# A change to a kernel

A Trainium2 kernel in raw Bass. Each change is traced through the code before it is run; then its result is given, and at the end why.

## The inputs

From the reference program:

~~~python
kernel_name = 'mk_xattn_ffn_d1_seqx_r4_fa3e8d'
~~~

The reference program's inputs, by name, type and shape:

~~~text
x: float32 [8, 256, 512]
fside_S2_0: float32 [256]
ctx_2048: float32 [8, 256, 512]
L0_xattn_k: float32 [32, 512]
L0_ffn_gate_w: float32 [8, 512]
L0_ffn_shared_wg: float32 [704, 512]
L0_ffn_shared_wu: float32 [704, 512]
L0_ffn_shared_wd: float32 [512, 704]
L0_ffn_exp_wg: float32 [8, 352, 512]
L0_ffn_exp_wu: float32 [8, 352, 512]
L0_ffn_exp_wd: float32 [8, 512, 352]
~~~

## The kernel

This version passes the check below. Parts that the changes do not touch are left out, as marked.

~~~python
from contextlib import ExitStack
import concourse.bass as bass
from concourse import mybir
ALU = mybir.AluOpType
ACT = mybir.ActivationFunctionType
AX_X = mybir.AxisListType.X
F32 = mybir.dt.float32
F16 = mybir.dt.float16
I32 = mybir.dt.int32
U32 = mybir.dt.uint32
P = 128
B, S, L = 8, 256, 512
NH = 8
H = S // NH
LB = L // P
HG = 8
G = H // HG
RG = HG * NH
TG = B * RG
Q = TG // P
T = B * S
COLS = B * NH * NH
E = 8
FF = 352
FK = -(-FF // P)
SFF = 704
SM = -(-SFF // P)
HALF = SFF % P
SH_GU = LB * 2 * SFF
SH_W = SH_GU + SM * L
SH_PIECE = 1024
SH_PIECES = -(-SH_W // SH_PIECE)
EX_W = 2 * LB * FF + FK * L
EX_PARTS = 4
EX_PIECE = EX_W // EX_PARTS
TILES = 2 * T // P + E - 1
EROWS = T + P
TROWS = E * EROWS + P
RING = 4
EPS = 1e-5
ROUTE_SCALE = 2.5
WS = 256.0
SLOTS = -(-TILES // RING) * RING
CONST_W = 4 * P + 20 + SLOTS + Q + 1
KREV = L + P
def xattn_moe(nc, x, ctx, ctx_hidden, skip, krev, gate_w, shared_w, expert_w, consts, table0, zeros, out):
    scaled = nc.dram_tensor("scaled_filters", [H, KREV], F32).ap()
# ... lines 48 to 51 left out
    pair_rows = nc.dram_tensor("pair_rows", [TROWS, L], F32).ap()
    table = nc.dram_tensor("pair_table", [TROWS, 2], I32).ap()
    with ExitStack() as stack:
        def sb(name, shape, dt):
            return stack.enter_context(nc.sbuf_tensor(name, shape, dt))
        def sem(name):
            return stack.enter_context(nc.semaphore(name))
        ps = stack.enter_context(nc.psum_tensor("banks", [P, 8, 512], F32))
        arena = sb("arena", [P, E * EX_W], F32)
        place = [0]
        def carve(words):
            place[0] += words
            return arena[:, place[0] - words:place[0]]
        kv = [carve(LB * COLS) for _ in range(2)]
        kvh = [carve(LB * COLS // 2).bitcast(F16) for _ in range(2)]
# ... lines 67 to 90 left out
        skipped = hm
        hTh = sb("hTh", [P, SM, TG], F16)
        hTl = sb("hTl", [P, SM, TG], F16)
        stages = sb("stages", [P, 2 * EX_PIECE], F32)
        stage = [stages[:, 0:EX_PIECE], stages[:, EX_PIECE:2 * EX_PIECE],
                 x_tok[1].rearrange("p q l -> p (q l)")[:, 0:EX_PIECE], mixT[:, 0:EX_PIECE]]
        early = [e * EX_W + EX_W for e in range(3)]
        def raw_piece(e, c):
            if isinstance(e, int) and 1 <= e <= 2:
                return arena[:, early[e] + c * EX_PIECE:early[e] + (c + 1) * EX_PIECE]
            return stage[c]
        kept = [stages[:, 0:Q * L].rearrange("p (q l) -> p q l", q=Q)] * 2 + [ctx_tok, normed]
        con = sb("con", [P, CONST_W], F32)
        ident, block8, before, ones = (con[:, i * P:(i + 1) * P] for i in range(4))
# ... lines 105 to 163 left out
        stage_in = [sem(f"stage_in{i}") for i in range(RING)]
        early_in = [[sem(f"early_in{e}{c}") for c in range(EX_PARTS)] for e in range(1, 3)]
        init_done = sem("init_done")
        base_stored = sem("base_stored")
# ... lines 168 to 206 left out
        hm_done = sem("hm_done")
        hh_ready = sem("hh_ready")
        hl_ready = sem("hl_ready")
        down_ready = sem("down_ready")
        base_ready = sem("base_ready")
        piece_h = sem("piece_h")
        shared_l = sem("shared_l")
        piece_l = sem("piece_l")
        gate_split_h = sem("gate_split_h")
        gate_split_l = sem("gate_split_l")
        tiles_ready = sem("tiles_ready")
        dve_step = sem("dve_step")
        pool_passed = sem("pool_passed")
        r_gu = sem("r_gu")
        r_silu = sem("r_silu")
        r_hm = sem("r_hm")
        r_xT = sem("r_xT")
        r_xh = sem("r_xh")
        r_xl = sem("r_xl")
        r_hT = sem("r_hT")
        r_hh = sem("r_hh")
        r_hl = sem("r_hl")
        r_down = sem("r_down")
        r_y = sem("r_y")
        bank = [ps[:, i, :] for i in range(8)]
        GATE, UP = bank[4], bank[5]
        def turns_of(name, g):
            if name == "prep":
                for q in range(Q):
                    yield tokT_done, Q * g + q + 1
                for q in range(Q):
                    yield skip_done, Q * g + q + 1
            elif name == "out":
                for q in range(Q):
                    yield x1_done, Q * g + q + 1
            elif name == "xf":
                for q in range(Q):
                    yield xfl_ready, Q * g + q + 1
                yield score_ready, g + 1
            elif name == "rank":
                yield rank_used, g + 1
        turn_order = [("prep", 0)]
        for g in range(G):
            turn_order += [("out", g - 1), ("xf", g - 1)] if g > 0 else []
            turn_order += [("rank", g - 1)] if 0 < g < G - 1 else []
            turn_order += [("prep", g + 1)] if g < G - 1 else []
        turn_order += [("out", G - 1), ("rank", G - 2), ("xf", G - 1), ("rank", G - 1)]
        turn_read = [t for name, g in turn_order for t in turns_of(name, g)]
        def turn_bank(name, g, k):
            n = sum(len(list(turns_of(*w))) for w in turn_order[:turn_order.index((name, g))])
            return bank[6 + (n + k) % 2]
        def backwards(v):
            return bass.AP(v.tensor, v.offset + L - 1, [v.ap[0], [-1, L]])
        def heads(v):
            return v.rearrange("p (a r) -> p a r", r=RG)
        def shared_width(i):
            return min(SH_PIECE, SH_W - i * SH_PIECE) if isinstance(i, int) else SH_PIECE
        def shared_piece(i, down, gate_up):
            down_pieces = d_n // SH_PIECE
            if isinstance(i, int) and i < down_pieces:
                return down[:, i * SH_PIECE:(i + 1) * SH_PIECE]
            return gate_up[:, bass.ds((i - down_pieces) * SH_PIECE, shared_width(i))]
        def half_tile(m):
            return isinstance(m, int) and m == 0
        def pieces_after(m):
            first = EX_PARTS * 2 + 3 * (m - 1)
            return [divmod(i, EX_PARTS) for i in range(first, min(first + 3, EX_PARTS * 5)) if m > 0]
        block = stack.enter_context(nc.Block())
        @block.sync
        def _(sp):
            def load_filter(s, par):
                sp.dma_start(filt_raw[par], filters[bass.ds(s, 1), :, :].rearrange("o p l -> (o p) l")
                             ).then_inc(filt_in[par], 16)
            def next_filter(s, par):
                sp.wait_ge(fl_ready, s - 1)
                load_filter(s, par)
            def load_rows(dst, src, done):
                for b2 in range(2):
                    sp.dma_start(dst[b2 * RG:(b2 + 1) * RG, :, :],
                                 src.rearrange("(q t) r l -> t r q l", t=2)[b2]).then_inc(done, 16)
            def load_context(g):
                sp.wait_ge(skip_done, Q * g)
                load_rows(ctx_tok, ctx_rows[g], ctx_in[g])
            def load_hidden(g):
                sp.dma_start(cT[g % 2], ctx_hidden[g]).then_inc(cT_in[g], 16)
            def store(dst, src, done):
                for b2 in range(2):
                    sp.dma_start(dst.rearrange("(q t) r l -> t r q l", t=2)[b2],
                                 src[b2 * RG:(b2 + 1) * RG, :, :]).then_inc(done, 16)
            def load_shared(i, par):
                sp.dma_start(stage[par][:, 0:SH_PIECE], shared_w[:, bass.ds(i * SH_PIECE, SH_PIECE)]
                             ).then_inc(stage_in[par], 16)
            def next_shared(i, par):
                sp.wait_ge(shared_l, i - 1)
                load_shared(i, par)
            def load_piece(e, c):
                done = early_in[e - 1][c] if isinstance(e, int) and 1 <= e <= 2 else stage_in[c]
                sp.dma_start(raw_piece(e, c), expert_w[bass.ds(e, 1), :, c * EX_PIECE:(c + 1) * EX_PIECE]
                             .rearrange("e p n -> (e p) n")).then_inc(done, 16)
            def load_expert(e):
                before = 0 if isinstance(e, int) and e == 3 else e - 1
                for c in range(EX_PARTS):
                    sp.wait_ge(piece_l, before * EX_PARTS + c + 1)
                    load_piece(e, c)
            load_rows(x_tok[0], x_rows[0], x_in[0])
            sp.dma_start(con[:], consts).then_inc(const_in, 16)
            sp.dma_start(filt_all, krev).then_inc(filt_all_in, 16)
            load_hidden(0)
            sp.dma_start(skip_col[:], skip).then_inc(small_in, 16)
            sp.dma_start(gate_raw[:], gate_w).then_inc(small_in, 16)
            load_rows(ctx_tok, ctx_rows[0], ctx_in[0])
            sp.wait_ge(filt_scaled, 1)
            sp.dma_start(scaled, filt_all).then_inc(filt_stored, 16)
            sp.wait_ge(filt_stored, 16)
            load_filter(0, 0)
            load_filter(1, 1)
            sp.wait_ge(ctx_in[0], 32)
            load_rows(x_tok[1], x_rows[1], x_in[1])
            load_shared(0, 0)
            load_shared(1, 1)
            sp.dma_start(table, table0).then_inc(init_done, 16)
            sp.dma_start(pair_rows[E * EROWS:TROWS, :], zeros).then_inc(init_done, 16)
            sp.dma_start(out[T:T + P, :], zeros).then_inc(init_done, 16)
            for g in range(G):
                s0 = g * HG
                next_filter(s0 + 2, 0)
                next_filter(s0 + 3, 1)
                if g == 0:
                    next_shared(2, 0)
                    load_hidden(1)
                elif g < G - 1:
                    if g >= 2:
                        sp.wait_ge(base_stored, 32 * (g - 1))
# ... lines 340 to 343 left out
                if g > 0:
                    if g == 1:
                        sp.wait_ge(shared_l, SH_PIECES)
                    elif g == 2:
                        sp.wait_ge(rows_sent, 16 * 2 * Q)
                    sp.wait_ge(xf_ready, Q * g)
# ... lines 350 to 354 left out
                if g == 0:
                    load_context(1)
                with sp.Fori(0, 2 if g < G - 1 else 1) as j:
                    for u in range(2):
                        next_filter(s0 + 6 + 2 * j + u, u)
# ... lines 360 to 369 left out
            sp.wait_ge(mix_done, H)
            for c in range(EX_PARTS):
                load_piece(1, c)
            sp.wait_ge(outT_ready, Q * G)
            load_piece(0, 3)
            for c in range(EX_PARTS):
                load_piece(2, c)
            load_expert(3)
            sp.wait_ge(base_ready, Q * (G - 1))
            store(out_rows[G - 2], x_tok[(G - 2) % 3], base_stored)
            with sp.Fori(4, E - 1) as e:
                load_expert(e)
            def load_tile(t, slot):
                r = sp.value_load(tile_row[0:1, bass.ds(t, 1)], min_val=0, max_val=TROWS - P)
                sp.dma_start(xg[slot], pair_rows[bass.ds(r, P), :]).then_inc(rows_in[slot], 16)
                sp.dma_start(ids[slot][:], table[bass.ds(r, P), :]).then_inc(ids_in[slot], 16)
# ... lines 386 to 393 left out
            store(out_rows[G - 1], x_tok[(G - 1) % 3], base_stored)
            with sp.Fori(0, TILES // RING - 1) as j:
                for u in range(RING):
                    sp.wait_ge(added, 16 * (j * RING + u + 1))
                    load_tile(RING + j * RING + u, u)
            for t in range(TILES // RING * RING, TILES):
                sp.wait_ge(added, 16 * (t - RING + 1))
                load_tile(t, t % RING)
            sp.wait_ge(base_stored, 32 * G)
            sp.wait_ge(init_done, 48)
            sp.wait_ge(added, 16 * TILES)
        @block.gpsimd
        def _(pool):
            def outer(s, h, g, par):
                v = heads(vT[g % 2])[:, :, bass.ds(h * NH, NH)]
                c = heads(cT[g % 2])[:, :, bass.ds(h * NH, NH)]
                shape = [P, LB * B, NH, NH]
                nc.gpsimd.tensor_tensor(kv[par].rearrange("p (a i j) -> p a i j", i=NH, j=NH),
                                        v[:, :, :, None].to_broadcast(shape), c[:, :, None, :].to_broadcast(shape),
                                        ALU.mult).then_inc(kv_ready, 1)
            def inverse_root(n):
                pool.wait_ge(var_ready, n + 1)
                nc.gpsimd.tensor_tensor(rstd[:], var_eps[:], minus_half, ALU.pow).then_inc(rstd_ready, 1)
            def place(q, k):
                return bass.IndirectOffsetOnAxis(ap=row[:, q, k:k + 1], axis=0)
            def send_rows(g):
                pool.wait_ge(pair_ready, g + 1)
                if g < G - 1:
                    pool.wait_ge(rows_kept, 16 * (g + 1))
                for q in range(Q):
                    for k in range(2):
                        nc.gpsimd.indirect_dma_start(out=pair_rows, out_offset=place(q, k), in_=kept[g][:, q, :],
                                                     in_offset=None).then_inc(rows_sent, 16)
            def send_pads():
                for e in range(E):
                    behind = bass.IndirectOffsetOnAxis(ap=pad_row[:, e:e + 1], axis=0)
                    nc.gpsimd.indirect_dma_start(out=pair_rows, out_offset=behind, in_=normed[:, 0, :],
                                                 in_offset=None).then_inc(pads_sent, 16)
            def send_pairs():
                for q in range(Q):
                    for k in range(2):
                        nc.gpsimd.indirect_dma_start(out=table, out_offset=place(q, k), in_=pair[:, q, k, :],
                                                     in_offset=None).then_inc(pairs_stored, 16)
            def filter_low(s, par):
                pool.wait_ge(fh_ready, s + 1)
                nc.gpsimd.tensor_tensor(fl[par], backwards(filt_raw[par]), fh[par], ALU.subtract).then_inc(fl_ready, 1)
            def piece(i, par):
                width = shared_width(i)
                pool.wait_ge(piece_h, i + 1)
                nc.gpsimd.tensor_tensor(shared_piece(i, d_l, gu_l), stage[par][:, 0:width], shared_piece(i, d_h, gu_h),
                                        ALU.subtract).then_inc(shared_l, 1)
# ... lines 445 to 453 left out
            for g in range(G):
                s0 = g * HG
                pool.wait_ge(kvl_ready, s0 + 1)
                outer(s0 + 2, 2, g, 0)
                inverse_root(2 * g if g > 0 else 1)
                filter_low(s0 + 2, 0)
                if g == 0:
# ... lines 461 to 464 left out
                if g == 0:
                    piece(2, 0)
                elif g >= 2:
                    send_pairs()
                with pool.Fori(0, 2) as j:
                    for u in range(2):
                        pool.wait_ge(kvl_ready, s0 + 3 + 2 * j + u)
# ... lines 472 to 484 left out
                if g == 0:
                    piece(7, 1)
                    piece(8, 0)
                    pool.wait_ge(init_done, 48)
                elif g < G - 1:
                    send_rows(g - 1)
            inverse_root(2 * G - 1)
# ... lines 492 to 496 left out
            def add_tile(t, slot):
                pool.wait_ge(r_y, t + 1)
                if not isinstance(t, int) or t > 0:
                    pool.wait_ge(added, 16 * t)
                pool.sem_inc(pool_passed, 1)
                pool.wait_ge(base_stored, 32 * G)
                nc.gpsimd.indirect_dma_start(
                    out=out, out_offset=bass.IndirectOffsetOnAxis(ap=ids[slot][:, 0:1], axis=0),
                    in_=yg[slot], in_offset=None, compute_op=ALU.add).then_inc(added, 16)
            add_tile(0, 0)
            with pool.Fori(0, (TILES - 3) // RING) as j:
                for u in range(1, RING + 1):
                    add_tile(RING * j + u, u % RING)
            for t in range(TILES - 2, TILES):
                add_tile(t, t % RING)
        @block.tensor
        def _(pe):
            turn = [0]
            def take():
                k = turn[0]
                turn[0] += 1
                if k >= 2:
                    pe.wait_ge(*turn_read[k - 2])
                return bank[6 + k % 2]
            def split_products(dst, w, x, n, first=0, end=None):
                for k in range(first, end or n):
                    (wh, wl), (xh, xl) = w(k), x(k)
                    nc.tensor.matmul(dst, wh, xh, start=(k == 0), stop=False)
                    nc.tensor.matmul(dst, wh, xl, start=False, stop=False)
                    last = nc.tensor.matmul(dst, wl, xh, start=False, stop=(k == n - 1))
                return last
            def convolve(s, par, first=False):
                pe.wait_ge(kvl_ready, s + 1)
                pe.wait_ge(fl_ready, s + 1)
                for n in range(LB):
                    if not first:
                        pe.wait_ge(prod_done, LB * s - LB + 1 + n)
                    last = split_products(
                        bank[n],
                        lambda m: (fh[par][:, (n - m) * P:(n - m + 1) * P], fl[par][:, (n - m) * P:(n - m + 1) * P]),
                        lambda m: (kvh[par][:, m * COLS:(m + 1) * COLS], kvl[par][:, m * COLS:(m + 1) * COLS]), n + 1)
                    last.then_inc(conv_ready, 1)
            def transpose_tile(dst, src, done):
                for lb in range(LB):
                    last = nc.tensor.transpose(dst[:, lb * P:(lb + 1) * P], src(lb), ident)
                last.then_inc(done, 1)
            def prepare(g):
                for q in range(Q):
                    t = take()
                    pe.wait_ge(v_ready, Q * g + q + 1)
                    transpose_tile(t, lambda lb: normed[:, q, lb * P:(lb + 1) * P], tokT_ready)
            def skip_sum(g, q):
                t = take()
                pe.wait_ge(skip_ready, Q * g + q + 1)
                nc.tensor.matmul(t, block8, skipped[:], start=True, stop=True).then_inc(skipsum_ready, 1)
            def mix_out(g):
                pe.wait_ge(mix_done, HG * (g + 1))
                for q in range(Q):
                    transpose_tile(take(), lambda lb: mixT[:, lb * TG + q * P:lb * TG + (q + 1) * P], outT_ready)
            def normed_out(g, q):
                t = take()
                pe.wait_ge(xf_ready, Q * g + q + 1)
                transpose_tile(t, lambda lb: normed[:, q, lb * P:(lb + 1) * P], xfT_ready)
            def logits(g):
                t = take()
                pe.wait_ge(xfl_ready, Q * (g + 1))
                pe.wait_ge(gate_split_l, 1)
                for q in range(Q):
                    last = split_products(
                        t[:, q * E:(q + 1) * E],
                        lambda lb: (xfh[:, lb, q * P:(q + 1) * P], xfl[:, lb, q * P:(q + 1) * P]),
                        lambda lb: (gate_h[:, lb * E:(lb + 1) * E], gate_l[:, lb * E:(lb + 1) * E]), LB)
                last.then_inc(logit_ready, 1)
            def ranks(g):
                t = take()
                pe.wait_ge(picked_ready, g + 1)
                for q in range(Q + 1):
                    for k in range(q):
                        last = nc.tensor.matmul(t[:, q * E:(q + 1) * E], ones, picked[:, k, :],
                                                start=(k == 0), stop=(k == Q - 1))
                    if q < Q:
                        nc.tensor.matmul(t[:, q * E:(q + 1) * E], before, picked[:, q, :], start=(q == 0), stop=True)
                last.then_inc(rank_ready, 1)
            def gate_up(g, m, banks=(GATE, UP), ahead=0):
                pe.wait_ge(hm_done, SM * g + m + 1 - ahead)
                if g > 0:
                    pe.wait_ge(base_ready, Q * g)
                for half, dst in enumerate(banks[0:1] if half_tile(m) else banks):
                    def weights(lb):
                        c = bass.ds(lb * 2 * SFF + half * (SFF - HALF) + m * P, P)
                        return gu_h[:, c], gu_l[:, c]
                    last = split_products(dst, weights, lambda lb: (xfh[:, lb, :], xfl[:, lb, :]), LB)
                last.then_inc(gu_ready, 1)
            def down(g, q):
                if q >= 2:
                    pe.wait_ge(base_ready, Q * g + q - 1)
                rows = [slice(0, HALF if half_tile(k) else P) for k in range(SM)]
                terms = (bank[4 + q % 2],
                         lambda k: (hTh[rows[k], k, q * P:(q + 1) * P], hTl[rows[k], k, q * P:(q + 1) * P]),
                         lambda k: (d_h[rows[k], k * L:(k + 1) * L], d_l[rows[k], k * L:(k + 1) * L]), SM)
                if q == 0:
                    pe.wait_ge(hm_done, SM * (g + 1) + (1 if g < G - 1 else 0))
                    pe.wait_ge(hl_ready, SM * (g + 1) - 1)
                    split_products(*terms, end=SM - 1)
                    pe.wait_ge(hl_ready, SM * (g + 1))
                    last = split_products(*terms, first=SM - 1)
                else:
                    last = split_products(*terms)
                last.then_inc(down_ready, 1)
            pe.wait_ge(const_in, 16)
            prepare(0)
            skip_sum(0, 0)
            skip_sum(0, 1)
            for g in range(G):
                s0 = g * HG
                convolve(s0, 0, first=(g == 0))
                if g == 1:
                    for q in range(Q):
# ... lines 615 to 620 left out
                if g > 0:
                    normed_out(g - 1, 0)
                    normed_out(g - 1, 1)
                else:
                    skip_sum(0, 2)
                    skip_sum(0, 3)
                convolve(s0 + 2, 0)
                if g > 0:
# ... lines 629 to 631 left out
                    gate_up(g - 1, 0)
                else:
                    prepare(1)
                convolve(s0 + 3, 1)
                if g > 0:
                    gate_up(g - 1, 1)
                with pe.Fori(0, 2) as j:
                    for u in range(2):
                        convolve(s0 + 4 + 2 * j + u, u)
# ... lines 641 to 664 left out
            def weights_of(t):
                return pe.value_load(tile_w[0:1, bass.ds(t, 1)], min_val=0, max_val=(E - 1) * 2 * EX_W)
            def need_of(t):
                return pe.value_load(tile_need[0:1, t:t + 1], min_val=EX_PARTS, max_val=E * EX_PARTS)
            pe.wait_ge(prod_done, LB * H)
            pairs_of_banks = ((GATE, UP), (bank[0], bank[1]))
            gate_up(G - 1, 0)
            ranks(G - 1)
            with pe.Fori(0, (SM - 2) // 2) as j:
                for u in range(2):
                    gate_up(G - 1, 1 + 2 * j + u, pairs_of_banks[(1 + u) % 2], 1)
            gate_up(G - 1, SM - 1, pairs_of_banks[(SM - 1) % 2], 1)
            def tile_in(t, slot, n):
                pe.wait_ge(rows_in[slot], 16 * n)
                transpose_tile(bank[2], lambda lb: xg[slot][:, lb * P:(lb + 1) * P], r_xT)
# ... lines 680 to 686 left out
            def tile_gate_up(t, par, w):
                pe.wait_ge(r_xl, t + 1)
                for half in range(2):
                    last = split_products(
                        bank[half][:, 0:FF],
                        lambda lb: (xgh[par][:, lb * P:(lb + 1) * P], xgl[par][:, lb * P:(lb + 1) * P]),
                        lambda lb: (experts[:, bass.ds(w + (half * LB + lb) * FF, FF)],
                                    experts[:, bass.ds(w + EX_W + (half * LB + lb) * FF, FF)]), LB)
                last.then_inc(r_gu, 1)
            def tile_hidden(t):
                pe.wait_ge(r_hm, t + 1)
                for k in range(FK):
                    c = min(k * P, FF - P)
                    last = nc.tensor.transpose(bank[3][:, k * P:(k + 1) * P], hm[:, c:c + P], ident)
                last.then_inc(r_hT, 1)
            def tile_down(t, w):
                pe.wait_ge(r_hl, t + 1)
                if not isinstance(t, int) or t > 0:
                    pe.wait_ge(r_y, t)
                last = split_products(
                    bank[4],
                    lambda k: (hgh[:, k * P:(k + 1) * P], hgl[:, k * P:(k + 1) * P]),
                    lambda k: (experts[:, bass.ds(w + 2 * LB * FF + k * L, L)],
                               experts[:, bass.ds(w + EX_W + 2 * LB * FF + k * L, L)]), FK)
                last.then_inc(r_down, 1)
# ... lines 712 to 715 left out
            for t in range(1, RING + 1):
# ... lines 717 to 723 left out
                tile_hidden(t)
            pe.wait_ge(piece_l, E * EX_PARTS)
            with pe.Fori(1, (TILES - 3) // RING) as j:
                for u in range(1, RING + 1):
                    t = RING * j + u
# ... lines 729 to 731 left out
                    tile_hidden(t)
            for t in range(TILES - 2, TILES):
                tile_gate_up(t, t % 2, weights_of(t))
                if t + 1 < TILES:
                    tile_in(t + 1, (t + 1) % RING, (t + 1) // RING + 1)
                tile_down(t - 1, weights_of(t - 1))
                tile_hidden(t)
            tile_down(TILES - 1, weights_of(TILES - 1))
        @block.scalar
        def _(act):
            def high_parts(s, par, n, reuse=True):
                act.wait_ge(filt_in[par], 16 * n)
                if reuse:
                    act.wait_ge(conv_ready, LB * s - LB)
                nc.scalar.activation(fh[par], backwards(filt_raw[par]), ACT.Copy).then_inc(fh_ready, 1)
                act.wait_ge(kv_ready, s + 1)
                nc.scalar.activation(kvh[par], kv[par], ACT.Copy).then_inc(kvh_ready, 1)
            def layer_norm(src, done):
                for q in range(Q):
                    nc.scalar.activation(normed[:, q, :], src[:, q, :], ACT.Identity, bias=shift[:, q:q + 1],
                                         scale=rstd[:, q:q + 1]).then_inc(done, 1)
            def values(g):
                act.wait_ge(v_shift_ready, g + 1)
                if g == 1:
                    act.wait_ge(skip_ready, Q)
                if g >= 2:
                    act.wait_ge(rows_kept, 16 * (g - 1))
                    act.wait_ge(xfT_ready, Q * (g - 1))
                layer_norm(x_tok[g % 3], v_ready)
            def turned(g):
                if g >= 2:
                    act.wait_ge(mix_done, HG * (g - 1))
                for q in range(Q):
                    act.wait_ge(tokT_ready, Q * g + q + 1)
                    nc.scalar.copy(vT[g % 2].rearrange("p (a t) -> p a t", a=LB)[:, :, q * P:(q + 1) * P],
                                   turn_bank("prep", g, q).rearrange("p (a t) -> p a t", a=LB)
                                   ).then_inc(tokT_done, 1)
            def feed_norm(g):
                act.wait_ge(shift_ready, g + 1)
                layer_norm(x_tok[g % 3], xf_ready)
            def normed_high(g, tiles=range(Q)):
                if g > 0:
                    act.wait_ge(gu_ready, SM * g)
                for q in tiles:
                    act.wait_ge(xfT_ready, Q * g + q + 1)
                    nc.scalar.copy(xfh[:, :, q * P:(q + 1) * P],
                                   turn_bank("xf", g, q).rearrange("p (a t) -> p a t", a=LB)).then_inc(xfh_ready, 1)
            def scores(g):
                act.wait_ge(logit_ready, g + 1)
                nc.scalar.activation(score[:], turn_bank("xf", g, Q)[:, 0:Q * E].rearrange("p (q e) -> p q e", e=E),
                                     ACT.Sigmoid, scale=1 / WS).then_inc(score_ready, 1)
            def gated(g, m, gate=GATE):
                act.wait_ge(gu_ready, SM * g + m + 1)
                p = slice(0, HALF if half_tile(m) else P)
                nc.scalar.activation(silu[p, :], gate[p, :], ACT.Silu, scale=1 / WS).then_inc(silu_ready, 1)
                act.wait_ge(hm_done, SM * g + m + 2)
                if g > 0:
                    act.wait_ge(down_ready, Q * g)
                nc.scalar.copy(hTh[p, bass.ds(m, 1), :].rearrange("p o t -> p (o t)"), hm[p, :]).then_inc(hh_ready, 1)
            def expert(e, *parts):
                for c in parts or range(EX_PARTS):
                    high = experts[:, e * (2 * EX_W) + c * EX_PIECE:e * (2 * EX_W) + (c + 1) * EX_PIECE]
                    if 2 <= e <= 3 and c == 0:
                        act.wait_ge(piece_l, EX_PARTS * e)
                    if e == 4 and c == 0:
                        act.wait_ge(rows_sent, 16 * 2 * Q * (G - 1))
                    if 1 <= e <= 2:
                        act.wait_ge(early_in[e - 1][c], 16)
                    else:
                        shared = len(range(c, SH_PIECES, 2)) if c < 2 else 0
                        act.wait_ge(stage_in[c], 16 * (shared + max(e - 1, 1)))
                    nc.scalar.activation(high, raw_piece(e, c), ACT.Copy, scale=WS).then_inc(piece_h, 1)
            def shared(i, par, n):
                act.wait_ge(stage_in[par], 16 * n)
                raw = stage[par][:, 0:shared_width(i)]
                nc.scalar.activation(shared_piece(i, d_h, gu_h), raw, ACT.Copy, scale=WS)
                nc.scalar.activation(raw, raw, ACT.Copy, scale=WS).then_inc(piece_h, 1)
            act.wait_ge(filt_all_in, 16)
            nc.scalar.activation(filt_all, filt_all, ACT.Copy, scale=WS).then_inc(filt_scaled, 1)
            act.wait_ge(small_in, 32)
            nc.scalar.activation(gate_h[:], gate_raw[:], ACT.Copy, scale=WS).then_inc(gate_split_h, 1)
            values(0)
            turned(0)
            high_parts(0, 0, 1, reuse=False)
            for g in range(G):
                s0 = g * HG
                high_parts(s0 + 1, 1, s0 // 2 + 1, reuse=(g > 0))
                if g == 0:
                    shared(0, 0, 1)
                high_parts(s0 + 2, 0, s0 // 2 + 2)
                if g == 0:
                    shared(1, 1, 1)
                else:
                    feed_norm(g - 1)
                    normed_high(g - 1, range(0, 2))
                high_parts(s0 + 3, 1, s0 // 2 + 2)
                if g == 0:
                    values(1)
                    turned(1)
                    shared(2, 0, 2)
                else:
                    normed_high(g - 1, range(2, Q))
                    scores(g - 1)
                    gated(g - 1, 0)
                with act.Fori(0, 2) as j:
                    for u in range(2):
                        if g == 0:
                            shared(3 + 2 * j + u, (1 + u) % 2, j + 2 + u)
                        high_parts(s0 + 4 + 2 * j + u, u, s0 // 2 + 3 + j)
                        if g > 0:
                            gated(g - 1, 1 + 2 * j + u)
                if g > 0:
                    gated(g - 1, SM - 1)
                if g < G - 1:
                    if g > 0:
                        values(g + 1)
                        turned(g + 1)
                    high_parts(s0 + HG, 0, s0 // 2 + HG // 2 + 1)
                if g == 0:
                    shared(7, 1, 4)
                    shared(8, 0, 5)
            act.wait_ge(mix_done, H)
            expert(0, 0, 1, 2)
            feed_norm(G - 1)
            normed_high(G - 1)
            expert(0, 3)
            expert(1, 0, 1)
            scores(G - 1)
            expert(1, 2, 3)
            gates = (GATE, bank[0])
            for m in range(SM):
                gated(G - 1, m, gates[m % 2])
                for e, c in pieces_after(m):
                    expert(e, c)
            def tile_high(t, par):
                act.wait_ge(r_xT, t + 1)
                nc.scalar.copy(xgh[par], bank[2]).then_inc(r_xh, 1)
            act.wait_ge(base_stored, 32 * (G - 1))
            for e in range(E - 3, E):
                if e == E - 2:
                    tile_high(0, 0)
                elif e == E - 1:
                    act.wait_ge(down_ready, Q * G)
                expert(e)
            def tile_silu(t):
                act.wait_ge(r_gu, t + 1)
                nc.scalar.activation(silu[:, 0:FF], bank[0][:, 0:FF], ACT.Silu, scale=1 / WS).then_inc(r_silu, 1)
            def tile_out(t, slot, n):
                act.wait_ge(ids_in[slot], 16 * n)
                act.wait_ge(r_down, t + 1)
                if not isinstance(t, int) or t >= RING:
                    act.wait_ge(added, 16 * (t - RING + 1))
                nc.scalar.activation(yg[slot], bank[4], ACT.Copy, scale=ids[slot][:, 1:2].bitcast(F32)
                                     ).then_inc(r_y, 1)
            def tile_hidden_high(t):
                act.wait_ge(r_hT, t + 1)
                nc.scalar.copy(hgh, bank[3][:, 0:FK * P]).then_inc(r_hh, 1)
            tile_silu(0)
            tile_high(1, 1)
            tile_hidden_high(0)
            for t in range(1, RING + 1):
                tile_silu(t)
                tile_high(t + 1, (t + 1) % 2)
                if t == 1:
                    act.wait_ge(base_stored, 32 * G)
                tile_out(t - 1, (t - 1) % RING, (t - 1) // RING + 1)
                tile_hidden_high(t)
            with act.Fori(1, (TILES - 3) // RING) as j:
                for u in range(1, RING + 1):
                    t = RING * j + u
                    tile_silu(t)
                    tile_high(t + 1, (u + 1) % 2)
                    tile_out(t - 1, u - 1, j + 1)
                    tile_hidden_high(t)
            for t in range(TILES - 2, TILES):
                tile_silu(t)
                if t + 1 < TILES:
                    tile_high(t + 1, (t + 1) % 2)
                tile_out(t - 1, (t - 1) % RING, (t - 1) // RING + 1)
                tile_hidden_high(t)
            tile_out(TILES - 1, (TILES - 1) % RING, (TILES - 1) // RING + 1)
        @block.vector
        def _(dve):
            steps = [0]
            def link(*ins):
                for i in ins:
                    i.then_inc(dve_step, 1)
                    steps[0] += 1
                dve.wait_ge(dve_step, steps[0])
            def low_parts(s, par):
                dve.wait_ge(kvh_ready, s + 1)
                nc.vector.tensor_tensor(kvl[par], kv[par], kvh[par], ALU.subtract).then_inc(kvl_ready, 1)
            def finish(s, h, g):
                products(s, h, g)
                total(s, h)
            def products(s, h, g):
                if not isinstance(s, int) or s > 0:
                    dve.wait_ge(mix_done, s)
                for n in range(LB):
                    dve.wait_ge(conv_ready, LB * s + n + 1)
                    c = heads(cT[g % 2])[:, n * B:(n + 1) * B, bass.ds(h * NH, NH)]
                    nc.vector.tensor_tensor(
                        prod[:, n * COLS:(n + 1) * COLS].rearrange("p (b i j) -> p b i j", i=NH, j=NH),
                        bank[n].rearrange("p (b i j) -> p b i j", i=NH, j=NH),
                        c[:, :, :, None].to_broadcast([P, B, NH, NH]), ALU.mult).then_inc(prod_done, 1)
            def total(s, h):
                dve.wait_ge(prod_done, LB * s + LB)
                nc.vector.tensor_reduce(heads(mixT)[:, :, bass.ds(h * NH, NH)],
                                        prod.rearrange("p (a i j) -> p a j i", i=NH, j=NH), AX_X, ALU.add
                                        ).then_inc(mix_done, 1)
            def moments(src):
                link(*[nc.vector.bn_stats(stats[:, q, :], src[:, q, :]) for q in range(Q)])
                link(*[nc.vector.bn_aggr(meanvar[:, q, :], stats[:, q, :]) for q in range(Q)])
                nc.vector.tensor_scalar(var_eps[:], meanvar[:, :, 1], EPS, None, ALU.add).then_inc(var_ready, 1)
            def shift_by(done):
                nc.vector.scalar_tensor_tensor(out=shift[:], in0=meanvar[:, :, 0], scalar=-1.0, in1=rstd[:],
                                               op0=ALU.mult, op1=ALU.mult).then_inc(done, 1)
            def value_moments(g):
                dve.wait_ge(x_in[g], 32)
                moments(x_tok[g % 3])
            def values(g):
                dve.wait_ge(rstd_ready, (0 if g == 0 else 2 * g - 1) + 1)
                shift_by(v_shift_ready)
            def skip_product(g, q):
                if q > 0:
                    dve.wait_ge(skipsum_ready, Q * g + q)
                dve.wait_ge(v_ready, Q * g + q + 1)
                dve.wait_ge(ctx_in[g], 32)
                nc.vector.scalar_tensor_tensor(out=skipped[:], in0=ctx_tok[:, q, :], scalar=skip_col[:, g:g + 1],
                                               in1=normed[:, q, :], op0=ALU.mult, op1=ALU.mult).then_inc(skip_ready, 1)
            def skip_term(g, q):
                dve.wait_ge(skipsum_ready, Q * g + q + 1)
                if q + 1 < Q:
                    skip_product(g, q + 1)
                c, r = ctx_tok[:, q, :], x_tok[g % 3][:, q, :]
                t = nc.vector.tensor_tensor(c, turn_bank("prep", g, 2 * Q + q), c, ALU.mult)
                link(t)
                nc.vector.tensor_tensor(r, r, c, ALU.add).then_inc(skip_done, 1)
            def normed_low(g, tiles=range(Q)):
                for q in tiles:
                    dve.wait_ge(xfh_ready, Q * g + q + 1)
                    c = slice(q * P, (q + 1) * P)
                    nc.vector.tensor_tensor(xfl[:, :, c], turn_bank("xf", g, q).rearrange("p (a t) -> p a t", a=LB),
                                            xfh[:, :, c], ALU.subtract).then_inc(xfl_ready, 1)
# ... lines 976 to 1012 left out
            def tile_table():
# ... lines 1014 to 1027 left out
                link(nc.vector.tensor_tensor(t_row[:], t_row[:], t_start, ALU.subtract),
                     nc.vector.tensor_scalar(tile_w[:], t_exp[:], float(E - 1), float(2 * EX_W), ALU.min, ALU.mult))
                link(nc.vector.tensor_scalar(t_exp[:], t_exp[:], float(E - 1), None, ALU.min))
                link(nc.vector.tensor_scalar(tile_need[:], t_exp[:], float(EX_PARTS), float(EX_PARTS), ALU.mult, ALU.add))
                nc.vector.tensor_scalar(tile_row[:], t_row[:], float(E * EROWS // P), float(P), ALU.min, ALU.mult
                                        ).then_inc(tiles_ready, 1)
            def gated(g, m, up=UP):
                dve.wait_ge(silu_ready, SM * g + m + 1)
                if not isinstance(m, int) or SM * g + m > 0:
                    dve.wait_ge(hl_ready, SM * g + m)
                p = slice(0, HALF if half_tile(m) else P)
                if half_tile(m):
                    up = GATE[HALF:2 * HALF, :]
                nc.vector.scalar_tensor_tensor(out=hm[p, :], in0=up, scalar=1 / WS, in1=silu[p, :], op0=ALU.mult,
                                               op1=ALU.mult).then_inc(hm_done, 1)
                dve.wait_ge(hh_ready, SM * g + m + 1)
                one = "p o t -> p (o t)"
                nc.vector.tensor_tensor(hTl[p, bass.ds(m, 1), :].rearrange(one), hm[p, :],
                                        hTh[p, bass.ds(m, 1), :].rearrange(one), ALU.subtract).then_inc(hl_ready, 1)
            def add_shared(g, q):
                dve.wait_ge(down_ready, Q * g + q + 1)
                r = x_tok[g % 3][:, q, :]
                nc.vector.scalar_tensor_tensor(out=r, in0=bank[4 + q % 2], scalar=1 / WS, in1=r, op0=ALU.mult,
                                               op1=ALU.add).then_inc(base_ready, 1)
            def mixed(g):
                for q in range(Q):
                    dve.wait_ge(outT_ready, Q * g + q + 1)
                    r = x_tok[g % 3][:, q, :]
                    nc.vector.scalar_tensor_tensor(out=r, in0=turn_bank("out", g, q), scalar=1 / WS, in1=r,
                                                   op0=ALU.mult, op1=ALU.add).then_inc(x1_done, 1)
                dve.wait_ge(x1_done, Q * (g + 1))
                moments(x_tok[g % 3])
            def mixed_shift(g):
                dve.wait_ge(rstd_ready, (2 * g + 2 if g < G - 1 else 2 * G - 1) + 1)
                shift_by(shift_ready)
            def expert_piece(e, c):
                at = e * (2 * EX_W) + c * EX_PIECE
                dve.wait_ge(piece_h, SH_PIECES + e * EX_PARTS + c + 1)
                nc.vector.scalar_tensor_tensor(
                    out=experts[:, bass.ds(at + EX_W, EX_PIECE)], in0=raw_piece(e, c), scalar=WS,
                    in1=experts[:, bass.ds(at, EX_PIECE)], op0=ALU.mult, op1=ALU.subtract).then_inc(piece_l, 1)
            def expert(e, *parts):
                for c in parts or range(EX_PARTS):
                    expert_piece(e, c)
            value_moments(0)
# ... lines 1073 to 1083 left out
            for g in range(G):
# ... lines 1085 to 1087 left out
                if g == 0:
                    total(s0, 0)
                else:
                    if g == 1:
                        skip_term(1, 2)
# ... lines 1093 to 1101 left out
                if g == 0:
                    skip_term(0, 2)
                    skip_term(0, 3)
                    values(1)
                else:
                    low_parts(s0 + 3, 1)
                    normed_low(g - 1, range(2, Q))
                if g == 0:
                    low_parts(s0 + 3, 1)
                finish(s0 + 2, 2, g)
                if g > 0:
                    pick(g - 1)
                    gated(g - 1, 0)
                with dve.Fori(0, 2) as j:
                    for u in range(2):
                        h = 4 + 2 * j + u
                        low_parts(s0 + h, u)
                        finish(s0 + h - 1, h - 1, g)
                        if g > 0:
                            gated(g - 1, 1 + 2 * j + u)
                if g == 0:
                    low_parts(s0 + HG, 0)
                finish(s0 + HG - 1, HG - 1, g)
                if g == 0:
                    skip_product(1, 0)
                    skip_term(1, 0)
                    skip_term(1, 1)
                else:
                    gated(g - 1, SM - 1)
                    if g < G - 1:
                        pairs(g - 1)
                        value_moments(g + 1)
                        values(g + 1)
                if 0 < g < G - 1:
                    add_shared(g - 1, 0)
                    add_shared(g - 1, 1)
                    skip_product(g + 1, 0)
                    skip_term(g + 1, 0)
                    add_shared(g - 1, 2)
                    skip_term(g + 1, 1)
                    skip_term(g + 1, 2)
                    low_parts(s0 + HG, 0)
                    add_shared(g - 1, 3)
                    skip_term(g + 1, 3)
            mixed(G - 1)
            add_shared(G - 2, 0)
            mixed_shift(G - 1)
            add_shared(G - 2, 1)
            pairs(G - 2)
            expert(0, 0, 1)
            add_shared(G - 2, 2)
            expert(0, 2)
            normed_low(G - 1, range(0, 2))
            add_shared(G - 2, 3)
            normed_low(G - 1, range(2, Q))
            expert(0, 3)
            expert(1, 0, 1)
            pick(G - 1)
            expert(1, 2, 3)
            ups = (UP, bank[1])
            for m in range(SM):
                gated(G - 1, m, ups[m % 2])
                if m == 0:
                    pairs(G - 1)
                for e, c in pieces_after(m):
                    expert_piece(e, c)
                if m == 3:
                    tile_table()
            def tile_low(t, par):
                dve.wait_ge(r_xh, t + 1)
                nc.vector.tensor_tensor(xgl[par], bank[2], xgh[par], ALU.subtract).then_inc(r_xl, 1)
            for e in range(E - 3, E):
                if e == E - 2:
                    tile_low(0, 0)
                expert(e)
                if e < E - 1:
                    add_shared(G - 1, 2 * (e - E + 3))
                    add_shared(G - 1, 2 * (e - E + 3) + 1)
            def tile_gated(t):
                dve.wait_ge(r_silu, t + 1)
                nc.vector.scalar_tensor_tensor(out=hm[:, 0:FF], in0=bank[1][:, 0:FF], scalar=1 / WS,
                                               in1=silu[:, 0:FF], op0=ALU.mult, op1=ALU.mult).then_inc(r_hm, 1)
            def tile_hidden_low(t):
                dve.wait_ge(r_hh, t + 1)
                nc.vector.tensor_tensor(hgl, bank[3][:, 0:FK * P], hgh, ALU.subtract).then_inc(r_hl, 1)
            tile_gated(0)
            tile_low(1, 1)
            tile_hidden_low(0)
            with dve.Fori(0, (TILES - 3) // 2) as j:
                for u in range(1, 3):
                    t = 2 * j + u
                    tile_gated(t)
                    tile_low(t + 1, (u + 1) % 2)
                    tile_hidden_low(t)
            for t in range(TILES - 2, TILES):
                tile_gated(t)
                if t + 1 < TILES:
                    tile_low(t + 1, (t + 1) % 2)
                tile_hidden_low(t)
def constants():
    import numpy as np
    con = np.zeros((P, CONST_W), np.float32)
    p = np.arange(P)
    con[:, 0:P] = np.eye(P)
    con[:, P:2 * P] = p[:, None] // NH == p[None, :] // NH
    con[:, 2 * P:3 * P] = p[:, None] < p[None, :]
    con[:, 3 * P:4 * P] = 1
    c = 4 * P
    con[:, c:c + 8] = np.arange(8)
    con[:, c + 8:c + 12] = -0.5
    con[:, c + 12:c + 20] = np.arange(E) * EROWS
    con[:, c + 20:c + 20 + SLOTS] = np.arange(SLOTS)
    con[:, -1] = p
    con[:, c + 20 + SLOTS:-1] = (np.arange(Q)[None] * 2 + p[:, None] // RG) * S + p[:, None] % RG
    table = np.zeros((TROWS, 2), np.int32)
    table[:, 0] = T + np.arange(TROWS) % P
    return con, table, np.zeros((P, L), np.float32)
def kernel(x, fside_S2_0, ctx_2048, L0_xattn_k, L0_ffn_gate_w, L0_ffn_shared_wg, L0_ffn_shared_wu, L0_ffn_shared_wd,
           L0_ffn_exp_wg, L0_ffn_exp_wu, L0_ffn_exp_wd):
    import numpy as np
    import concourse.bacc as bacc
    from concourse.bass_utils import run_bass_kernel_spmd
    def rows(w, n):
        w = w.reshape(*w.shape[:-2], n, P, w.shape[-1])
        w = np.moveaxis(w, -3, -2)
        return w.reshape(*w.shape[:-2], n * w.shape[-1])
    def padded(w, n):
        return np.concatenate([w, np.zeros((*w.shape[:-1], n - w.shape[-1]), w.dtype)], -1)
    a = {k: np.asarray(v) for k, v in dict(
        x=x, skip=fside_S2_0, ctx=ctx_2048, k=L0_xattn_k, gate=L0_ffn_gate_w, sg=L0_ffn_shared_wg, su=L0_ffn_shared_wu,
        sd=L0_ffn_shared_wd, eg=L0_ffn_exp_wg, eu=L0_ffn_exp_wu, ed=L0_ffn_exp_wd).items()}
    con, table, zeros = constants()
    gate, up, whole = a["sg"].T, a["su"].T, SFF - HALF
    gu = np.concatenate([gate[:, whole:], up[:, whole:], gate[:, 0:whole], up[:, 0:whole]], -1)
    sd = np.concatenate([padded(a["sd"][:, whole:], P), a["sd"][:, 0:whole]], -1).T
    ed = a["ed"]
    whole = (FK - 1) * P
    last = np.concatenate([np.zeros((E, L, FK * P - FF), ed.dtype), ed[:, :, whole:]], -1)
    ed = np.concatenate([ed[:, :, 0:whole], last], -1)
    t = lambda w: np.swapaxes(w, -1, -2)
    arrays = {
        "x": a["x"], "ctx": a["ctx"],
        "ctx_hidden": a["ctx"].reshape(B, G, RG, LB, P).transpose(1, 4, 3, 0, 2).reshape(G, P, LB * TG),
        "skip": np.tile(a["skip"].reshape(G, RG).T, (2, 1)),
        "krev": padded(a["k"][:, ::-1], KREV),
        "gate_w": rows(a["gate"].T, LB),
        "shared_w": padded(np.concatenate([rows(sd, SM), rows(gu, LB)], -1), SH_PIECES * SH_PIECE),
        "expert_w": np.concatenate([rows(t(a["eg"]), LB), rows(t(a["eu"]), LB), rows(t(ed), FK)], -1),
        "consts": con, "table0": table, "zeros": zeros,
    }
    arrays = {f"in_{k}": np.ascontiguousarray(v) for k, v in arrays.items()}
    nc = bacc.Bacc("TRN2", target_bir_lowering=False, num_devices=1)
    args = [nc.dram_tensor(k, v.shape, mybir.dt.from_np(v.dtype), kind="ExternalInput").ap() for k, v in arrays.items()]
    out = nc.dram_tensor("out", (T + P, L), F32, kind="ExternalOutput").ap()
    xattn_moe(nc, *args, out)
    r = run_bass_kernel_spmd(nc, [arrays], core_ids=[0])
    return r.results[0]["out"][0:T].reshape(B, S, L)
~~~

## The check

Each version is built for the chip and then run in the instruction-level simulator with its race detector on. The run must end, and the outputs must be finite and agree with the reference within bounds. A version can fail by a data race, a semaphore race, a deadlock, NaN or inf, wrong values, a read of memory that it has not written, or a refusal by the build. The simulator fills memory that was never written with NaN and refuses most reads of bytes that still belong to an earlier tile.

## Change 1, to the kernel above

~~~diff
--- before.py
+++ after.py
@@ -269,8 +269,8 @@
         def half_tile(m):
             return isinstance(m, int) and m == 0
         def pieces_after(m):
-            first = EX_PARTS * 2 + 3 * (m - 1)
-            return [divmod(i, EX_PARTS) for i in range(first, min(first + 3, EX_PARTS * 5)) if m > 0]
+            first = EX_PARTS * 2 + 2 * (m - 1)
+            return [divmod(i, EX_PARTS) for i in range(first, min(first + 2, EX_PARTS * 5)) if m > 0]
         block = stack.enter_context(nc.Block())
         @block.sync
         def _(sp):
@@ -867,12 +867,9 @@
                 act.wait_ge(r_xT, t + 1)
                 nc.scalar.copy(xgh[par], bank[2]).then_inc(r_xh, 1)
             act.wait_ge(base_stored, 32 * (G - 1))
-            for e in range(E - 3, E):
-                if e == E - 2:
-                    tile_high(0, 0)
-                elif e == E - 1:
-                    act.wait_ge(down_ready, Q * G)
-                expert(e)
+            expert(E - 3)
+            tile_high(0, 0)
+            expert(E - 2)
             def tile_silu(t):
                 act.wait_ge(r_gu, t + 1)
                 nc.scalar.activation(silu[:, 0:FF], bank[0][:, 0:FF], ACT.Silu, scale=1 / WS).then_inc(r_silu, 1)
@@ -889,6 +886,7 @@
             tile_silu(0)
             tile_high(1, 1)
             tile_hidden_high(0)
+            act.wait_ge(down_ready, Q * G)
             for t in range(1, RING + 1):
                 tile_silu(t)
                 tile_high(t + 1, (t + 1) % 2)
@@ -896,6 +894,7 @@
                     act.wait_ge(base_stored, 32 * G)
                 tile_out(t - 1, (t - 1) % RING, (t - 1) // RING + 1)
                 tile_hidden_high(t)
+                expert(E - 1, t - 1)
             with act.Fori(1, (TILES - 3) // RING) as j:
                 for u in range(1, RING + 1):
                     t = RING * j + u
@@ -1170,13 +1169,13 @@
             def tile_low(t, par):
                 dve.wait_ge(r_xh, t + 1)
                 nc.vector.tensor_tensor(xgl[par], bank[2], xgh[par], ALU.subtract).then_inc(r_xl, 1)
-            for e in range(E - 3, E):
-                if e == E - 2:
-                    tile_low(0, 0)
-                expert(e)
-                if e < E - 1:
-                    add_shared(G - 1, 2 * (e - E + 3))
-                    add_shared(G - 1, 2 * (e - E + 3) + 1)
+            expert(E - 3)
+            add_shared(G - 1, 0)
+            add_shared(G - 1, 1)
+            tile_low(0, 0)
+            expert(E - 2)
+            add_shared(G - 1, 2)
+            add_shared(G - 1, 3)
             def tile_gated(t):
                 dve.wait_ge(r_silu, t + 1)
                 nc.vector.scalar_tensor_tensor(out=hm[:, 0:FF], in0=bank[1][:, 0:FF], scalar=1 / WS,
@@ -1187,7 +1186,12 @@
             tile_gated(0)
             tile_low(1, 1)
             tile_hidden_low(0)
-            with dve.Fori(0, (TILES - 3) // 2) as j:
+            for t in range(1, EX_PARTS + 1):
+                tile_gated(t)
+                tile_low(t + 1, (t + 1) % 2)
+                tile_hidden_low(t)
+                expert(E - 1, t - 1)
+            with dve.Fori(EX_PARTS // 2, (TILES - 3) // 2) as j:
                 for u in range(1, 3):
                     t = 2 * j + u
                     tile_gated(t)
~~~

### Trace

1. The hunks, in the diff's order.
 - `pieces_after(m)`: start index `8 + 2 * (m - 1)` and two pieces per m, where it was `3 * (m - 1)` and three. It drives ACT `expert(e, c)` and DVE `expert_piece(e, c)`, so it touches `experts`, `stage`, `piece_h`, `piece_l`, `stage_in` and `early_in`.
 - ACT tail: `expert(E - 3)`, `tile_high(0, 0)`, `expert(E - 2)`. Expert 7 and the `down_ready` wait leave this place.
 - ACT: `act.wait_ge(down_ready, Q * G)` now follows `tile_hidden_high(0)`.
 - ACT first tile loop: `expert(E - 1, t - 1)` at the end of each trip.
 - DVE tail: `expert(5)`, `add_shared` 0 and 1, `tile_low(0, 0)`, `expert(6)`, `add_shared` 2 and 3.
 - DVE: an unrolled loop for t = 1..4 with `expert(E - 1, t - 1)`, and the `Fori` starts at `EX_PARTS // 2` = 2.

2. Constants. FF = 352 gives FK = 3. EX_W = 2·4·352 + 3·512 = 4352, EX_PIECE = 1088, EX_PARTS = 4. SFF = 704 gives SM = 6. SH_W = 5632 + 3072 = 8704, so SH_PIECES = 9. TILES = 32 + 7 = 39. `Fori` has an exclusive end: `Fori(0, 2)` with two u covers filters s0+4..s0+7.

3. `pieces_after` by hand, for `for m in range(SM)`, m = 0..5. At m = 0 the list is empty because of `if m > 0`.
 - m=1: 8, 9, which are (2,0) and (2,1).
 - m=2: 10, 11, which are (2,2) and (2,3).
 - m=3: 12, 13, which are (3,0) and (3,1).
 - m=4: 14, 15, which are (3,2) and (3,3).
 - m=5: 16, 17, which are (4,0) and (4,1).
 Before the change, m = 1..4 gave 8..19 and m = 5 gave nothing. The new list stops at 17. Are 18 and 19, (4,2) and (4,3), issued elsewhere? After the loop, both printed tails start with `expert(E - 3)`, which is expert 5, then 6, then 7. Neither ACT nor DVE has any printed call that converts (4,2) or (4,3).

4. What the shortfall does to the counters. `piece_h` gets one increment per shared piece (9) and one per expert piece. After the m loop it is 9 + 18 = 27. `piece_l` gets one per `expert_piece`, so 18 after the loop. Both are increments on the engines' own instructions, and no other printed increment exists.

5. SP's side. `load_expert(4)` runs with `before = 3` and waits `piece_l` at 13, 14, 15, 16. All of these are reached, so all four expert 4 pieces are loaded. `load_expert(5)` has `before = 4` and waits `piece_l` at 17, 18, 19, 20 for c = 0..3. With `piece_l` at 18, c = 0 and c = 1 load, and c = 2 is held at 19. The next increment must come from DVE's first piece of expert 5.

6. DVE's side. After m = 5, `expert(E - 3)` runs `expert_piece(5, 0)`, whose wait is `dve.wait_ge(piece_h, SH_PIECES + e * EX_PARTS + c + 1)` = 9 + 20 + 1 = 30. `piece_h` is 27 after the loop, so three more ACT pieces are needed.

7. ACT's side. Its tail waits `base_stored` at 32·(G-1), fed by SP's store of group G-2. That store stands before SP's `Fori(4, E - 1)`, so it is issued. Then `expert(5)`:
 - (5,0): `shared` = 5, wait `stage_in[0]` at 16·(5 + 4) = 144. Its loads are 5 shared pieces and experts 0, 3, 4, 5, nine in all, so it passes. `piece_h` becomes 28.
 - (5,1): `shared` = 4, wait `stage_in[1]` at 16·(4 + 4) = 128, also met. `piece_h` becomes 29.
 - (5,2): `shared` = 0, wait `stage_in[2]` at 16·4 = 64. Loads so far are experts 0, 3, 4, which give 48. The fourth is SP's (5,2), held in step 5.

8. The cycle closes. ACT waits for SP's load of (5,2), SP waits for `piece_l` = 19, DVE waits for `piece_h` = 30 before it can raise `piece_l`, and `piece_h` stands at 29 until ACT passes (5,2). Could another engine break it? No printed line of Pool or PE increments `piece_l`, `piece_h` or `stage_in`. The left-out SP lines 386 to 393 come after the `Fori` in which SP is held. The values do not depend on timing, so the stop holds on every schedule.

9. Could a race be met before this point? The new order up to m = 5 delays each piece or leaves it in place. (2,0) waits `piece_l` at 8, which is DVE's (1,3); (3,0) at m = 3 waits for 12, and DVE issues 10 and 11 after its `gated` of m = 2, with their highs made by ACT at m = 2. Experts 2 and 3 are written over the early regions of experts 1 and 2, at words 2·EX_W and 3·EX_W, and those two waits cover all of their reads. (4,0) at m = 5 keeps its wait `rows_sent` at 16·2·Q·(G-1). The stage refills for expert 5 parts 0 and 1 follow `piece_l` 17 and 18, after DVE's reads of (4,0) and (4,1). The printed waits order these.

10. The tile part, which is reached only if the stop were absent. DVE trips t = 1..4 match ACT's t = 1..RING with RING = 4, and `expert(E - 1, t - 1)` passes c = 0 as the one-element tuple `(0,)`, which is truthy, so `parts or range(EX_PARTS)` yields only part 0. DVE's `Fori(2, 18)` with t = 2j + u covers 5..36 and the tail 37 and 38, so no tile is doubled or skipped. `add_shared` still precedes the tile loop. PE's `piece_l` wait for 32 would see at most 30 in any case, again two short.

11. Weighing. The two missing pieces of expert 4 are certain from printed lines, and the hang among ACT, SP and DVE in steps 5 to 8 follows with fixed numbers. Stale or unwritten halves of expert 4 would be a later fault, which the run never reaches. The bodies of `pairs`, `pick` and `tile_table` are partly left out, but they stand before the cycle and nothing in it rests on them. The forecast is a deadlock, with ACT held at (5,2), SP at `piece_l` 19 and DVE at `piece_h` 30.

Verdict before the run: it deadlocks (chance of passing: 2 in 100).

### Result

The version deadlocked.

~~~text
DeadlockException: Deadlock detected!
simulate(): machine quiescent with 62 timeline(s) still parked — deadlock:
  core 0 I-1184: parked on SemWait { wait: SyncWait { sync_type: semaphore, id: 201, ant_name: Some("r_y"), wait_mode: sem_ge_imm, wait_value: Some(1), wait_reg: None }, receive_overhead_ns: 8 }
  core 0 I-4295: parked on SemWait { wait: SyncWait { sync_type: semaphore, id: 182, ant_name: Some("base_ready"), wait_mode: sem_ge_imm, wait_value: Some(13), wait_reg: None }, receive_overhead_ns: 29 }
~~~

## Trying a fix

Steps 3 to 8 found it. Of 62 parked timelines two are shown: `r_y` 1 is Pool's `add_tile(0, 0)`, `base_ready` 13 (12 + 2 - 1) is PE's `down(3, 2)`. Both sit downstream of DVE's held `expert(E - 3)`. Pieces (4,2) and (4,3) must return on ACT and DVE.

~~~diff
--- before.py
+++ after.py
@@ -867,4 +867,5 @@
                 act.wait_ge(r_xT, t + 1)
                 nc.scalar.copy(xgh[par], bank[2]).then_inc(r_xh, 1)
+            expert(E - 4, 2, 3)
             act.wait_ge(base_stored, 32 * (G - 1))
             expert(E - 3)
@@ -1170,4 +1171,5 @@
                 dve.wait_ge(r_xh, t + 1)
                 nc.vector.tensor_tensor(xgl[par], bank[2], xgh[par], ALU.subtract).then_inc(r_xl, 1)
+            expert(E - 4, 2, 3)
             expert(E - 3)
             add_shared(G - 1, 0)
~~~

The two pieces bring `piece_h` to 29 and `piece_l` to 20, so SP can load all of expert 5 and DVE's wait at 30 is met by ACT's (5,0). The totals become 41 and 32, which PE's last `piece_l` wait needs. The remaining risk is the deferred expert 7: tile buffers declared in left-out lines might share its stage or arena bytes, and early tiles might need it. The printed waits show no such conflict. Chance of passing: 82 in 100.

The patched version passed the check.

The pass confirms that the two missing conversions closed the cycle and that the counts now meet their waits, in the simulator only, as the patched version was not run on a chip. It cures the fault, and the only waits that it adds are those inside the restored conversions. It gives up spreading (4,2) and (4,3) among the last gates: they now follow the `m` loop. The split of expert 7 over the tile trips is kept.

## Why change 1 failed

The rule is the code's own: every count that a wait names needs matching increments, and none of those increments may itself depend on that wait. Before the change, three pieces for each of m = 1..4 made exactly twelve, the whole of experts 2 to 4. A chip would hang too, as the Trainium skill's page on hangs names unsatisfiable semaphore waits as a cause.

The trace in hindsight. The forecast was right, with the right cause. Step 3 decided it by listing the pieces for each m, and steps 5 to 8 turned the shortage into the cycle. Step 9 places the raw pieces over experts 2 and 3, but the printed code omits the definition of `experts`, so that part rested on left-out lines. The patched version keeps the tile-loop split of step 10 and passed, so in the simulator that split was not a fault. The two-short `piece_l` wait of step 10 was the same shortage, gone with the patch.

To carry over. When the number of work pieces per loop trip is changed, list the pieces over all trips and in the calls around the loop, and check that the union still covers everything that cumulative semaphore waits count, on every engine that shares the list.
